# A change to a kernel

A Trainium2 kernel in raw Bass. Each change is traced through the code before it is run; then its result is given, and at the end why.

## The inputs

From the reference program:

~~~python
kernel_name = 'mk_xattn_ffn_d1_seqx_r8_b5b2c8'
~~~

The reference program's inputs, by name, type and shape:

~~~text
x: float32 [8, 128, 512]
ctx_4096: float32 [8, 128, 512]
pos_BxS2: int32 [8, 128]
mask_BxSxS2_ik0: int32 [8, 128, 128]
L0_xattn_Wq: float32 [512, 4096]
L0_xattn_Wk: float32 [512, 1024]
L0_xattn_Wv: float32 [512, 1024]
L0_xattn_Wo: float32 [4096, 512]
L0_ffn_router_weight: float32 [64, 512]
L0_ffn_router_bias: float32 [64]
L0_ffn_expert_bias: float32 [64, 512]
~~~

## The kernel

This version passes the check below. Parts that the changes do not touch are left out, as marked.

~~~python
from contextlib import ExitStack
import numpy as np
import concourse.bass as bass
from concourse import mybir
F32 = mybir.dt.float32
F32R = mybir.dt.float32r
BF16 = mybir.dt.bfloat16
I32 = mybir.dt.int32
ALU = mybir.AluOpType
ACT = mybir.ActivationFunctionType
X_AXIS = mybir.AxisListType.X
B, S, E = 8, 128, 512
KV, GH, D = 8, 4, 128
NX, TOP = 64, 8
MAX_POS, THETA = 512, 10000.0
EPS = 1e-5
SCALE = float(D) ** -0.5
MASKED = -(2.0**100)
P = 128
W = 512
C = E // P
T = B * S
HALF = D // 2
HB = W // S
NH = T // W
KB = KV // GH
STEPS = KV * B
QT = KV * NH * GH
AHEAD = 7
FIRST = 2
U_K = 0
U_V = U_K + KV * NH
U_Q = U_V + KB * B
X_AFTER = 5
KEYS = [(0, 0), (1, 0), (0, 1), (1, 1)] + [(g, half) for g in range(2, KV) for half in range(NH)]
RA, RB = 2, 4
A_Q = KV
B_O = KB * C
FF = 4
WK = 4
def xattn_ffn(nc, x, ctx, pos, mask, rope, wq, wk, wv, wo, router, router_bias, expert_bias, out):
    with ExitStack() as stack:
        kib = 1024
        base = -(-nc.sbuf_base // 32) * 32
        def at(name, cols, dt, offset, parts=P):
            return nc.alloc_sbuf_tensor_at(name, [parts] + cols, dt, offset=base + int(offset * kib))
        def bank(name):
            return stack.enter_context(nc.psum_tensor(name, [P, W], F32))
        def sem(name):
            return stack.enter_context(nc.semaphore(name))
        xT_hi = at("xT_hi", [C, T], F32R, 0)
        xT_lo = at("xT_lo", [C, T], F32R, 16)
        resid = at("resid", [B, E], F32, 32)
        cosT = at("cosT", [T], F32, 48)
        sinT = at("sinT", [T], F32, 52)
        mask_bias = at("mask_bias", [B, S], BF16, 56)
        kT = at("kT", [KV, T], F32, 58)
        values = at("values", [B, KV * D], F32, 90)
        table = at("table", [B, 2 * D], F32, 90)
        mask_in = at("mask_in", [B, S], I32, 98)
        ctx_in = at("ctx_in", [C, T], F32, 74)
        ff_x = at("ff_x", [FF, E], F32, 58)
        ff_xT = at("ff_xT", [E], F32, 66)
# ... lines 64 to 68 left out
        ff_keptT = at("ff_keptT", [S], F32, 73, NX)
        wv_hi = [at("wv0_hi", [C, W], F32R, 122), at("wv1_hi", [C, W], F32R, 138)]
        wv_lo = [at("wv0_lo", [C, W], F32R, 130), at("wv1_lo", [C, W], F32R, 146)]
        wq_hi = at("wq_hi", [GH, C, D], F32R, 122)
        wq_lo = at("wq_lo", [GH, C, D], F32R, 130)
        wk_hi = at("wk_hi", [WK, C, D], F32R, 138)
        wk_lo = at("wk_lo", [WK, C, D], F32R, 146)
        qT = at("qT", [2, GH, W], F32, 138)
        ctxT_hi = at("ctxT_hi", [C, T], F32R, 154)
        ctxT_lo = at("ctxT_lo", [C, T], F32R, 170)
        wo_hi = at("wo_hi", [GH, E], F32R, 154)
# ... lines 80 to 87 left out
        ring_a = at("ring_a", [RA, W], F32, 186)
        ring_b = at("ring_b", [RB, W], F32, 190)
        rot = at("rot", [2, W], F32, 198)
        x_norm = at("x_norm", [2, E], F32, 198)
        ident = at("ident", [P], F32, 202)
        routerT = at("routerT", [C, NX], F32, 202.5)
        ebias = at("ebias", [E], F32, 203.5, NX)
        ones = at("ones", [P], F32, 206.75, 1)
        rbias = at("rbias", [NX], F32, 205.5, 1)
# ... lines 97 to 100 left out
        x_stats = at("x_stats", [B, 6], F32, 206)
        x_mv = at("x_mv", [B, 2], F32, 206.1875)
        x_var = at("x_var", [B], F32, 206.25)
        x_rstd = at("x_rstd", [B], F32, 206.28125)
        power = at("power", [B], F32, 206.3125)
# ... lines 106 to 119 left out
        proj = [bank("proj0"), bank("proj1")]
        score = [bank("score0"), bank("score1")]
        probT = bank("probT")
        attnT = bank("attnT")
        outp = [bank("outp0"), bank("outp1")]
        key_banks = proj + outp
        table_bank = [score[0], score[1], probT, attnT]
        mixes = [[(proj[1], slice(0, E))]] * (B - 2) + [[(score[1], slice(0, E))],
                                                        [(score[0], slice(0, E // 2)), (probT, slice(E // 2, E))]]
        x_bank = [probT, attnT]
# ... lines 130 to 136 left out
        dma_router = sem("dma_router")
        dma_ffn = sem("dma_ffn")
        dma_out = [sem("dma_out0"), sem("dma_out1")]
        ident_done = sem("ident_done")
        ones_done = sem("ones_done")
        power_done = sem("power_done")
        pos_wrapped = sem("pos_wrapped")
        pos_summed = sem("pos_summed")
        pos_done = sem("pos_done")
        x_counted = sem("x_counted")
        x_averaged = sem("x_averaged")
        var_done = sem("var_done")
        rstd_done = sem("rstd_done")
        norm_done = sem("norm_done")
        mask_done = sem("mask_done")
        table_ps = sem("table_ps")
        table_done = sem("table_done")
        proj_done = sem("proj_done")
        ctx_hi = sem("ctx_hi")
        ctx_lo = sem("ctx_lo")
        x_ps = sem("x_ps")
        x_hi = sem("x_hi")
        x_lo = sem("x_lo")
        proj_free = sem("proj_free")
        rot_done = sem("rot_done")
        sin_done = sem("sin_done")
        rope_done = sem("rope_done")
        a_hi = sem("a_hi")
        a_lo = sem("a_lo")
        b_hi = sem("b_hi")
        b_lo = sem("b_lo")
# ... lines 168 to 203 left out
        f_added = sem("f_added")
        f_out = sem("f_out")
        def projection_bank(u):
            return key_banks[u % len(key_banks)] if u < U_V else proj[u % 2]
        block = stack.enter_context(nc.Block())
        def wait_ring(eng, sems, r, ring):
            r0, g, per = r if isinstance(r, tuple) else (r, 0, 0)
            eng.wait_ge(sems[r0 % ring], 16 * (r0 // ring + 1) + g * (16 * per // ring))
        def heads(tile):
            return tile.rearrange("p (h k) -> p h k", h=GH)
        def chunks(tile):
            return tile.rearrange("p (c k) -> p c k", c=C)
        @block.sync
        def _(sp):
            def load_wo(g, h):
                sp.wait_ge(b_lo, B_O - RB + h + 1 + g * GH)
                sp.dma_start(ring_b[:, h, :], wo[bass.ds(g * (GH * D) + h * D, D), :]).then_inc(dma_b[h % RB], 16)
            def load_wq(g, h):
                sp.wait_ge(a_lo, A_Q - RA + h + 1 + g * GH)
                sp.dma_start(ring_a[:, h % RA, :], wq[bass.ds(g * (GH * P) + h * P, P), :]).then_inc(dma_a[h % RA], 16)
            def load_wv(i):
                half, c = i // C, i % C
                sp.dma_start(ring_b[:, i % RB, :], wv[c * P:(c + 1) * P, half * W:(half + 1) * W]).then_inc(dma_b[i % RB], 16)
            for half in range(NH):
                sp.dma_start(ring_a[:, half, :], wk[half]).then_inc(dma_a[half], 16)
                for c in range(C):
                    cols = slice(half * W, (half + 1) * W)
                    sp.dma_start(ctx_in[:, c, cols], ctx[c * P:(c + 1) * P, cols]).then_inc(dma_ctx[half * C + c], 16)
            for r in range(RA, KV):
                sp.wait_ge(a_lo, r - RA + 1)
                sp.dma_start(ring_a[:, r % RA, :], wk[r]).then_inc(dma_a[r % RA], 16)
                if r == RA + 1:
                    sp.wait_ge(dma_table[B - 1], 16)
                    for half in range(NH):
                        rows = slice(half * HB, (half + 1) * HB)
                        sp.dma_start(resid[:, rows, :], x[rows].rearrange("b s e -> s b e")).then_inc(dma_x[half], 16)
                if r == RA + 2:
                    sp.dma_start(mask_in[:, :, :], mask).then_inc(dma_mask, 16)
                    sp.dma_start(routerT[:, :, :], router).then_inc(dma_router, 16)
                    sp.dma_start(ebias[:, :], expert_bias).then_inc(dma_ffn, 16)
                    sp.dma_start(rbias[:, :], router_bias.unsqueeze(0)).then_inc(dma_ffn, 16)
                if r == RA + 3:
                    for i in range(RB):
                        load_wv(i)
            for i in range(RB, KB * C):
                sp.wait_ge(b_lo, i - RB + 1)
                load_wv(i)
            load_wq(0, 0)
            load_wq(0, 1)
            for h in range(GH):
                load_wo(0, h)
            load_wq(0, 2)
            load_wq(0, 3)
            load_wq(1, 0)
            load_wq(1, 1)
            def stream(g):
                for h in range(GH):
                    load_wo(g + 1, h)
                load_wq(g + 1, 2)
                load_wq(g + 1, 3)
# ... lines 264 to 268 left out
            for b in range(B):
                for i, (_, cols) in enumerate(mixes[b]):
                    sp.wait_ge(f_out, b + i + 1)
                    sp.dma_start(out[b, :, cols], ff_out[:, b % 2, cols]).then_inc(dma_out[b % 2], 16)
            for i, stored in enumerate(dma_out):
                sp.wait_ge(stored, 16 * sum(len(mixes[b]) for b in range(i, B, 2)))
        @block.gpsimd
        def _(pool):
            def rotate(k, half):
                k0, g, per = k
                pool.wait_ge(rot_done, k0 + 1 + g * per)
                pool.tensor_tensor(rot[:, k0 % 2, :], rot[:, k0 % 2, :], sinT[:, half * W:(half + 1) * W],
                                   ALU.mult).then_inc(sin_done, 1)
            def lo_a(dst, hi, slot, count):
                pool.wait_ge(a_hi, count)
                pool.tensor_tensor(dst, chunks(ring_a[:, slot, :]), hi.bitcast(F32), ALU.subtract).then_inc(a_lo, 1)
            def lo_b(dst, hi, slot, count):
                pool.wait_ge(b_hi, count)
                pool.tensor_tensor(dst, ring_b[:, slot, :], hi.bitcast(F32), ALU.subtract).then_inc(b_lo, 1)
            pool.memset(ident[:, :], 0.0).then_inc(ident_done, 1)
            pool.memset(power[:, :], -0.5).then_inc(power_done, 1)
            pool.memset(ones[:, :], 1.0).then_inc(ones_done, 1)
            pool.wait_ge(ident_done, 1)
            pool.affine_select(out=ident[:, :], in_=ident[:, :], compare_op=ALU.not_equal, fill=1.0, base=0,
                               pattern=[[-1, P]], channel_multiplier=1).then_inc(ident_done, 1)
            pool.wait_ge(pos_done, 1)
            for b in range(B):
                pool.indirect_dma_start(table[:, b, :], None, rope,
                                        bass.IndirectOffsetOnAxis(ap=pos_idx[:, b:b + 1], axis=0),
                                        bounds_check=MAX_POS - 1).then_inc(dma_table[b], 16)
            for k, (g, half) in enumerate(KEYS):
                if g == 0:
                    pool.wait_ge(table_done, 2 * (half + 1))
                rotate((k, 0, 0), half)
                if k % NH == NH - 1:
                    i = k // NH
                    if i + 2 < KV:
                        lo_a(wk_lo[:, (i + 2) % WK], wk_hi[:, (i + 2) % WK], i % RA, i + 3)
                    if 3 <= i < 3 + C:
                        lo_b(wv_lo[0][:, i - 3, :], wv_hi[0][:, i - 3, :], (i - 3) % RB, i - 2)
            pool.wait_ge(power_done, 1)
            pool.wait_ge(var_done, 1)
            pool.tensor_tensor(x_rstd[:, :], x_var[:, :], power[:, :], ALU.pow).then_inc(rstd_done, 1)
            for i in range(C, 2 * C):
                lo_b(wv_lo[1][:, i - C, :], wv_hi[1][:, i - C, :], i % RB, i + 1)
            for h in range(GH):
                lo_a(wq_lo[:, h], wq_hi[:, h], h % RA, A_Q + h + 1)
            def soften(p, count):
                pool.wait_ge(rsum_done, count)
                pool.tensor_tensor(probs[:, p], probs[:, p], rsum[:, p, :].unsqueeze(2).broadcast_to([P, GH, S]),
                                   ALU.mult).then_inc(soft_done, 1)
            def lo_v(g, b, first):
                n = b + g * B
                pool.wait_ge(vhi_done, n + 1)
                if not (first and b < 2):
                    pool.wait_ge(pv_done, n - 1)
                pool.tensor_tensor(v_lo[:, b % 2, :], values[:, b, bass.ds(g * D, D)], v_hi[:, b % 2, :].bitcast(F32),
                                   ALU.subtract).then_inc(vlo_done, 1)
            for j in range(AHEAD):
                rotate((KV * NH + j, 0, 0), j // GH % NH)
# ... lines 329 to 351 left out
            def ffn(b):
                if b >= 3:
                    ffn_add(b - 3)
                if 1 <= b < B + 1:
                    ffn_rstd(b - 1)
            def ffn_rstd(b):
                pool.wait_ge(f_var, b + 1)
                if b >= 1:
                    pool.wait_ge(f_x, b)
                pool.tensor_tensor(ff_rstd[:, :], ff_var[:, :], power[:, 0:1], ALU.pow).then_inc(f_rstd, 1)
            def ffn_add(b):
                pool.wait_ge(f_scaled, b + 1)
                pool.tensor_tensor(resid[:, b, :], ff_x[:, b % FF, :], resid[:, b, :], ALU.add).then_inc(f_added, 1)
# ... lines 365 to 374 left out
        def _(act):
            def swap_halves(u, k):
                u0, k0, g, per = u[0], k, u[1], u[2]
                bank = projection_bank(u0)
                act.wait_ge(proj_done, u0 + 1 + g * per)
                if k0 >= 2:
                    act.wait_ge(rope_done, k0 - 1 + g * per)
                act.activation(rot[0:HALF, k0 % 2, :], bank[HALF:P, :], ACT.Copy)
                act.activation(rot[HALF:P, k0 % 2, :], bank[0:HALF, :], ACT.Copy).then_inc(rot_done, 1)
            def hi_a(dst, slot):
                act.activation(dst, chunks(ring_a[:, slot, :]), ACT.Copy).then_inc(a_hi, 1)
            def hi_b(dst, slot):
                act.activation(dst, ring_b[:, slot, :], ACT.Copy).then_inc(b_hi, 1)
            def hi_x(b):
                act.wait_ge(x_ps, b + 1)
                act.activation(xT_hi[:, :, b * S:(b + 1) * S], chunks(x_bank[b % 2][:, :]), ACT.Copy).then_inc(x_hi, 1)
            act.dma_start(pos_in[:, :], pos).then_inc(dma_pos, 16)
            act.wait_ge(power_done, 1)
            act.activation(warm[:, :], power[:, 0:1], ACT.Exp)
            def copy_table(half):
                for kind, dst in enumerate((cosT, sinT)):
                    i = 2 * half + kind
                    act.wait_ge(table_ps, i + 1)
                    act.activation(dst[:, half * W:(half + 1) * W], table_bank[i][:, :], ACT.Copy).then_inc(table_done, 1)
            for half in range(NH):
                wait_ring(act, dma_a, half, RA)
                hi_a(wk_hi[:, half], half)
                for c in range(C):
                    cols = slice(half * W, (half + 1) * W)
                    act.wait_ge(dma_ctx[half * C + c], 16)
                    act.activation(ctxT_hi[:, c, cols], ctx_in[:, c, cols], ACT.Copy).then_inc(ctx_hi, 1)
            for k in range(KV * NH):
                swap_halves((U_K + k, 0, 0), k)
                if 1 <= k <= NH:
                    copy_table(k - 1)
                if k % NH == NH - 1:
                    i = k // NH
                    if i + 2 < KV:
                        wait_ring(act, dma_a, i + 2, RA)
                        hi_a(wk_hi[:, (i + 2) % WK], i % RA)
                    if 3 <= i < 3 + C:
                        wait_ring(act, dma_b, i - 3, RB)
                        hi_b(wv_hi[0][:, i - 3, :], (i - 3) % RB)
            for i in range(C, 2 * C):
                wait_ring(act, dma_b, i, RB)
                hi_b(wv_hi[1][:, i - C, :], i % RB)
            for b in range(B - GH):
                hi_x(b)
            act.wait_ge(proj_done, U_V + B)
            for h in range(GH):
                wait_ring(act, dma_a, A_Q + h, RA)
                hi_a(wq_hi[:, h], h % RA)
                hi_x(B - GH + h)
            def exps(p, count, first=False):
                act.wait_ge(max_done, count)
                if not first:
                    act.wait_ge(pt_done, count - FIRST)
                for h in range(GH):
                    last = act.activation(probs[:, p, h, :], heads(score[p][:, :])[:, h, :], ACT.Exp,
                                          bias=negmax[:, p, h:h + 1], accum_out=sums[:, p, h:h + 1])
                last.then_inc(exp_done, 1)
            def hi_v(g, b, first):
                if not (first and b < 2):
                    act.wait_ge(pv_done, b + g * B - 1)
                act.activation(v_hi[:, b % 2, :], values[:, b, bass.ds(g * D, D)], ACT.Copy).then_inc(vhi_done, 1)
            def hi_p(n, first):
                act.wait_ge(pt_done, n + 1)
                if not first:
                    act.wait_ge(pv_done, n)
                act.activation(pT_hi[:, :], probT[:, :], ACT.Copy).then_inc(pt_hi, 1)
            def hi_wo(g, h):
                wait_ring(act, dma_b, (B_O + h, g, GH), RB)
                hi_b(wo_hi[:, h, :], h)
# ... lines 448 to 496 left out
            def ffn_xT(b):
                act.wait_ge(f_xT, b + 1)
                if b >= 1:
                    act.wait_ge(f_logit, b)
                act.activation(ff_xT[:, :], proj[0][:, :], ACT.Copy).then_inc(f_xTs, 1)
            def ffn_scale(b):
                act.wait_ge(f_wsum, b + 1)
                act.activation(ff_x[:, b % FF, :], ff_x[:, b % FF, :], ACT.Copy,
                               scale=ff_wsum[:, b % 2:b % 2 + 1]).then_inc(f_scaled, 1)
            def ffn_exp(b):
                act.wait_ge(f_max, b + 1)
                if b >= 1:
                    act.wait_ge(f_prob, b)
                act.activation(ff_exp[:, :], proj[0][:, 0:NX], ACT.Exp, bias=ff_negmax[:, :],
                               accum_out=ff_sum[:, :]).then_inc(f_exp, 1)
            def ffn_kept(b):
                act.wait_ge(f_keptT, b + 1)
                if b >= 1:
                    act.wait_ge(f_mix, b)
                act.activation(ff_keptT[:, :], mixes[b][0][0][0:NX, 0:S], ACT.Copy).then_inc(f_keptTs, 1)
# ... lines 517 to 532 left out
        def _(dve):
            def times_cos(u, k, g, per, dst, half):
                dve.wait_ge(rot_done, k + 1 + g * per)
                dve.tensor_tensor(dst, projection_bank(u)[:, :], cosT[:, half * W:(half + 1) * W],
                                  ALU.mult).then_inc(proj_free, 1)
            def add_rotated(u, k, g, per, dst):
                dve.wait_ge(sin_done, k + 1 + g * per)
                dve.wait_ge(proj_free, u + 1 + g * per)
                dve.tensor_tensor(dst, dst, rot[:, k % 2, :], ALU.add).then_inc(rope_done, 1)
            dve.wait_ge(dma_pos, 16)
            dve.tensor_scalar(pos_wrap[:, :], pos_in[:, :], 0.0, float(MAX_POS), ALU.is_lt, ALU.mult).then_inc(pos_wrapped, 1)
            dve.wait_ge(pos_wrapped, 1)
            dve.tensor_tensor(pos_sum[:, :], pos_in[:, :], pos_wrap[:, :], ALU.add).then_inc(pos_summed, 1)
            dve.wait_ge(pos_summed, 1)
            dve.tensor_scalar(pos_idx[:, :], pos_sum[:, :], 0.0, float(MAX_POS - 1), ALU.max, ALU.min).then_inc(pos_done, 1)
            for half in range(NH):
                dve.wait_ge(a_hi, half + 1)
                dve.tensor_tensor(wk_lo[:, half], chunks(ring_a[:, half, :]), wk_hi[:, half].bitcast(F32), ALU.subtract).then_inc(a_lo, 1)
                for c in range(C):
                    cols = slice(half * W, (half + 1) * W)
                    dve.wait_ge(ctx_hi, half * C + c + 1)
                    dve.tensor_tensor(ctxT_lo[:, c, cols], ctx_in[:, c, cols], ctxT_hi[:, c, cols].bitcast(F32),
                                      ALU.subtract).then_inc(ctx_lo, 1)
            for k, (g, half) in enumerate(KEYS):
                dst = kT[:, g, half * W:(half + 1) * W]
                if g == 0:
                    dve.wait_ge(table_done, 2 * (half + 1))
                times_cos(U_K + k, k, 0, 0, dst, half)
                add_rotated(U_K + k, k, 0, 0, dst)
                if k % NH == NH - 1:
                    b = k // NH
                    if b % HB == 0:
                        dve.wait_ge(dma_x[b // HB], 16)
                    dve.bn_stats(x_stats[:, b, :], resid[:, b, :]).then_inc(x_counted, 1)
                if k == KV:
                    dve.wait_ge(dma_mask, 16)
                    dve.tensor_scalar(mask_bias[:, :, :], mask_in[:, :, :], 0.0, MASKED, ALU.is_equal, ALU.mult).then_inc(mask_done, 1)
            def copy_values(i):
                half, b = i // B, i % B
                dve.wait_ge(proj_done, U_V + i + 1)
                dve.tensor_copy(values[:, b, half * W:(half + 1) * W], proj[i % 2][:, :]).then_inc(proj_free, 1)
            def normalise_x(b):
                if b >= 2:
                    dve.wait_ge(x_ps, b - 1)
                dve.tensor_scalar(x_norm[:, b % 2, :], resid[:, b, :], x_mv[:, b, 0:1], x_rstd[:, b:b + 1],
                                  ALU.subtract, ALU.mult).then_inc(norm_done, 1)
            def lo_x(b):
                rows = slice(b * S, (b + 1) * S)
                dve.wait_ge(x_hi, b + 1)
                dve.tensor_tensor(xT_lo[:, :, rows], chunks(x_bank[b % 2][:, :]), xT_hi[:, :, rows].bitcast(F32),
                                  ALU.subtract).then_inc(x_lo, 1)
            for i in range(KB * B):
                copy_values(i)
                if i == 0:
                    dve.wait_ge(x_counted, B)
                    for b in range(B):
                        dve.bn_aggr(x_mv[:, b, :], x_stats[:, b, :]).then_inc(x_averaged, 1)
                    dve.wait_ge(x_averaged, B)
                    dve.tensor_scalar(x_var[:, :], x_mv[:, :, 1], EPS, None, ALU.add).then_inc(var_done, 1)
                if i == X_AFTER - 2:
                    dve.wait_ge(rope_done, KV * NH)
                    dve.wait_ge(rstd_done, 1)
                if 0 <= i - X_AFTER + 2 < B:
                    normalise_x(i - X_AFTER + 2)
                if 0 <= i - X_AFTER - 1 < B:
                    lo_x(i - X_AFTER - 1)
            def rope_query(b0, g, part):
                j = b0
                half = j // GH
                dst = qT[:, half % 2, j % GH, :]
                if part == 0:
                    times_cos(U_Q + j, KV * NH + j, g, B, dst, half % NH)
                else:
                    add_rotated(U_Q + j, KV * NH + j, g, B, dst)
            def mask_scores(p, b, count):
                dve.wait_ge(qk_done, count)
                dve.scalar_tensor_tensor(heads(score[p][:, :]), heads(score[p][:, :]), SCALE,
                                         mask_bias[:, b, :].unsqueeze(1).broadcast_to([P, GH, S]),
                                         ALU.mult, ALU.add).then_inc(masked, 1)
            def row_max(p, count, first=False):
                dve.wait_ge(masked, count)
                if not first:
                    dve.wait_ge(exp_done, count - 2)
                dve.tensor_reduce(negmax[:, p, :], heads(score[p][:, :]), X_AXIS, ALU.max, negate=True).then_inc(max_done, 1)
            def invert_sums(p, count, first=False):
                dve.wait_ge(exp_done, count)
                if not first:
                    dve.wait_ge(soft_done, count - 2)
                dve.reciprocal(rsum[:, p, :], sums[:, p, :]).then_inc(rsum_done, 1)
# ... lines 622 to 630 left out
            def accumulate(b, count, first):
                dve.wait_ge(o_done, count * GH)
                if not first:
                    dve.wait_ge(acc_done, count - B)
                dve.tensor_tensor(resid[:, b, :], resid[:, b, :], outp[b % 2][:, :], ALU.add).then_inc(acc_done, 1)
            def lo_p(n, first=False):
                dve.wait_ge(pt_hi, n + 1)
                if not first:
                    dve.wait_ge(pv_done, n)
                dve.tensor_tensor(pT_lo[:, :], probT[:, :], pT_hi[:, :].bitcast(F32), ALU.subtract).then_inc(pt_lo, 1)
            def lo_o(n, first=False):
                dve.wait_ge(ot_hi, n + 1)
                if not first:
                    dve.wait_ge(o_done, n * GH)
                dve.tensor_tensor(oT_lo[:, :], attnT[:, :], oT_hi[:, :].bitcast(F32), ALU.subtract).then_inc(ot_lo, 1)
# ... lines 646 to 702 left out
            def ffn_norm(b):
                dve.wait_ge(f_rstd, b + 1)
                if b >= FF:
                    dve.wait_ge(f_xT, b - FF + 1)
                    dve.wait_ge(f_added, b - FF + 1)
                dve.tensor_scalar(ff_x[:, b % FF, :], resid[:, b, :], ff_mv[:, 0:1], ff_rstd[:, :],
                                  ALU.subtract, ALU.mult).then_inc(f_x, 1)
            def ffn_max(b):
                dve.wait_ge(f_logit, b + 1)
                if b >= 1:
                    dve.wait_ge(f_exp, b)
                dve.tensor_reduce(ff_negmax[:, :], proj[0][:, 0:NX], X_AXIS, ALU.max, negate=True).then_inc(f_max, 1)
# ... lines 715 to 756 left out
        def _(pe):
            def pair(ps, operands, start, stop):
                s_hi, s_lo, m_hi, m_lo = operands
                pe.matmul(ps, s_hi, m_hi, start=start, stop=False)
                pe.matmul(ps, s_hi, m_lo, start=False, stop=False)
                return pe.matmul(ps, s_lo, m_hi, start=False, stop=stop)
            def three(ps, pairs):
                for i, operands in enumerate(pairs):
                    last = pair(ps, operands, i == 0, i == len(pairs) - 1)
                return last
            def transpose_table(half):
                for b in range(half * HB, (half + 1) * HB):
                    pe.wait_ge(dma_table[b], 16)
                for kind in range(2):
                    i = 2 * half + kind
                    for b in range(HB):
                        last = pe.transpose(table_bank[i][:, b * S:(b + 1) * S], table[:, half * HB + b, kind * D:(kind + 1) * D],
                                            ident[:, :])
                    last.then_inc(table_ps, 1)
            for k, (g, half) in enumerate(KEYS):
                u = U_K + k
                if g < 2 or half == 0:
                    pe.wait_ge(a_lo, g + 1)
                if k >= len(key_banks):
                    pe.wait_ge(proj_free, u - len(key_banks) + 1)
                cols = slice(half * W, (half + 1) * W)
                for c in range(C):
                    if g == 0:
                        pe.wait_ge(ctx_lo, half * C + c + 1)
                    last = pair(projection_bank(u)[:, :], (wk_hi[:, g % WK, c, :], wk_lo[:, g % WK, c, :],
                                                           ctxT_hi[:, c, cols], ctxT_lo[:, c, cols]), c == 0, c == C - 1)
                last.then_inc(proj_done, 1)
                if k == 1:
                    pe.wait_ge(ident_done, 2)
                if 1 <= k <= NH:
                    transpose_table(k - 1)
            for i in range(KB * B):
                half, b = i // B, i % B
                if b == 0:
                    pe.wait_ge(b_lo, (half + 1) * C)
                u = U_V + i
                pe.wait_ge(proj_free, u - 1 if i >= 2 else u - len(key_banks) + 1)
                rows = slice(b * S, (b + 1) * S)
                three(proj[u % 2][:, :], [(ctxT_hi[:, c, rows], ctxT_lo[:, c, rows],
                                           wv_hi[half][:, c, :], wv_lo[half][:, c, :]) for c in range(C)]).then_inc(proj_done, 1)
                t = i - X_AFTER
                if 0 <= t < B:
                    pe.wait_ge(norm_done, t + 1)
                    if t == 0:
                        pe.wait_ge(table_done, 2 * NH)
                    if t >= 2:
                        pe.wait_ge(x_lo, t - 1)
                    for c in range(C):
                        last = pe.transpose(x_bank[t % 2][:, c * P:(c + 1) * P], x_norm[:, t % 2, c * P:(c + 1) * P], ident[:, :])
                    last.then_inc(x_ps, 1)
            def project_query(b0, g):
                h, half = b0 % GH, b0 // GH % NH
                if half == 0:
                    pe.wait_ge(a_lo, A_Q + b0 // B * GH + h + 1 + g * GH)
                pe.wait_ge(proj_free, U_Q + b0 - 1 + g * B)
                cols = slice(half * W, (half + 1) * W)
                three(proj[b0 % 2][:, :], [(wq_hi[:, h, c, :], wq_lo[:, h, c, :],
                                            xT_hi[:, c, cols], xT_lo[:, c, cols]) for c in range(C)]).then_inc(proj_done, 1)
            def scores(b0, g, first=False):
                p, b = b0 % 2, b0 % B
                half = b0 // HB
                pe.wait_ge(rope_done, KV * NH + (half + 1) * GH + g * B)
                if not first:
                    pe.wait_ge(exp_done, b0 - 1 + g * B)
# ... lines 826 to 903 left out
            def ffn_mix(b):
                pe.wait_ge(f_keptTs, b + 1)
                for bank, cols in mixes[b]:
                    pe.matmul(bank[:, cols], ff_keptT[:, :], ebias[:, cols], start=True, stop=True).then_inc(f_mix, 1)
# ... lines 908 to 930 left out
def rope_table():
    inv = (np.float32(1.0) / np.float32(THETA) ** (np.arange(0, D, 2, dtype=np.float32) / np.float32(D))).astype(np.float32)
    angle = np.arange(MAX_POS, dtype=np.float32)[:, None] * inv[None, :]
    cos, sin = np.cos(angle), np.sin(angle)
    return np.concatenate([cos, cos, -sin, sin], axis=1).astype(np.float32)
def kernel(x, ctx_4096, pos_BxS2, mask_BxSxS2_ik0, L0_xattn_Wq, L0_xattn_Wk, L0_xattn_Wv, L0_xattn_Wo,
# ... lines 937 to 939 left out
    def tiled(w, n):
        return w.reshape(C, P, n, D).transpose(2, 1, 0, 3).reshape(n, P, C * D)
# ... lines 942 to 948 left out
        "wk": tiled(np.asarray(L0_xattn_Wk), KV),
# ... lines 950 to 957 left out
    ins = [nc.dram_tensor(k, a.shape, mybir.dt.from_np(a.dtype), kind="ExternalInput").ap() for k, a in arrays.items()]
    out = nc.dram_tensor("out", (B, S, E), F32, kind="ExternalOutput").ap()
# ... lines 960 to 962 left out
~~~

## The check

Each version is built for the chip and then run in the instruction-level simulator with its race detector on. The run must end, and the outputs must be finite and agree with the reference within bounds. A version can fail by a data race, a semaphore race, a deadlock, NaN or inf, wrong values, a read of memory that it has not written, or a refusal by the build. The simulator fills memory that was never written with NaN and refuses most reads of bytes that still belong to an earlier tile.

## Change 1, to the kernel above

~~~diff
--- before.py
+++ after.py
@@ -28,11 +28,13 @@
 QT = KV * NH * GH
 AHEAD = 7
 FIRST = 2
-U_K = 0
-U_V = U_K + KV * NH
-U_Q = U_V + KB * B
-X_AFTER = 5
-KEYS = [(0, 0), (1, 0), (0, 1), (1, 1)] + [(g, half) for g in range(2, KV) for half in range(NH)]
+U_V = 0
+U_K = U_V + KB * B
+U_Q = U_K + KV * NH
+TABLE_AFTER = 5, 7
+X_AFTER = 10
+WARM = 10
+KEYS = [(g, half) for g in range(KV) for half in range(NH)]
 RA, RB = 2, 4
 A_Q = KV
 B_O = KB * C
@@ -56,8 +58,8 @@
         mask_bias = at("mask_bias", [B, S], BF16, 56)
         kT = at("kT", [KV, T], F32, 58)
         values = at("values", [B, KV * D], F32, 90)
-        table = at("table", [B, 2 * D], F32, 90)
-        mask_in = at("mask_in", [B, S], I32, 98)
+        table = at("table", [B, 2 * D], F32, 58)
+        mask_in = at("mask_in", [B, S], I32, 66)
         ctx_in = at("ctx_in", [C, T], F32, 74)
         ff_x = at("ff_x", [FF, E], F32, 58)
         ff_xT = at("ff_xT", [E], F32, 66)
@@ -69,11 +71,11 @@
         ff_keptT = at("ff_keptT", [S], F32, 73, NX)
         wv_hi = [at("wv0_hi", [C, W], F32R, 122), at("wv1_hi", [C, W], F32R, 138)]
         wv_lo = [at("wv0_lo", [C, W], F32R, 130), at("wv1_lo", [C, W], F32R, 146)]
-        wq_hi = at("wq_hi", [GH, C, D], F32R, 122)
-        wq_lo = at("wq_lo", [GH, C, D], F32R, 130)
-        wk_hi = at("wk_hi", [WK, C, D], F32R, 138)
-        wk_lo = at("wk_lo", [WK, C, D], F32R, 146)
-        qT = at("qT", [2, GH, W], F32, 138)
+        wk_hi = at("wk_hi", [WK, C, D], F32R, 122)
+        wk_lo = at("wk_lo", [WK, C, D], F32R, 130)
+        qT = at("qT", [2, GH, W], F32, 122)
+        wq_hi = at("wq_hi", [GH, C, D], F32R, 138)
+        wq_lo = at("wq_lo", [GH, C, D], F32R, 146)
         ctxT_hi = at("ctxT_hi", [C, T], F32R, 154)
         ctxT_lo = at("ctxT_lo", [C, T], F32R, 170)
         wo_hi = at("wo_hi", [GH, E], F32R, 154)
@@ -122,7 +124,7 @@
         probT = bank("probT")
         attnT = bank("attnT")
         outp = [bank("outp0"), bank("outp1")]
-        key_banks = proj + outp
+        early_banks = proj + outp
         table_bank = [score[0], score[1], probT, attnT]
         mixes = [[(proj[1], slice(0, E))]] * (B - 2) + [[(score[1], slice(0, E))],
                                                         [(score[0], slice(0, E // 2)), (probT, slice(E // 2, E))]]
@@ -137,6 +139,7 @@
         dma_router = sem("dma_router")
         dma_ffn = sem("dma_ffn")
         dma_out = [sem("dma_out0"), sem("dma_out1")]
+        warm_done = sem("warm_done")
         ident_done = sem("ident_done")
         ones_done = sem("ones_done")
         power_done = sem("power_done")
@@ -204,7 +207,7 @@
         f_added = sem("f_added")
         f_out = sem("f_out")
         def projection_bank(u):
-            return key_banks[u % len(key_banks)] if u < U_V else proj[u % 2]
+            return early_banks[u % len(early_banks)] if u < U_Q else proj[u % 2]
         block = stack.enter_context(nc.Block())
         def wait_ring(eng, sems, r, ring):
             r0, g, per = r if isinstance(r, tuple) else (r, 0, 0)
@@ -224,30 +227,31 @@
             def load_wv(i):
                 half, c = i // C, i % C
                 sp.dma_start(ring_b[:, i % RB, :], wv[c * P:(c + 1) * P, half * W:(half + 1) * W]).then_inc(dma_b[i % RB], 16)
-            for half in range(NH):
-                sp.dma_start(ring_a[:, half, :], wk[half]).then_inc(dma_a[half], 16)
-                for c in range(C):
-                    cols = slice(half * W, (half + 1) * W)
-                    sp.dma_start(ctx_in[:, c, cols], ctx[c * P:(c + 1) * P, cols]).then_inc(dma_ctx[half * C + c], 16)
+            def load_ctx(half, c):
+                cols = slice(half * W, (half + 1) * W)
+                sp.dma_start(ctx_in[:, c, cols], ctx[c * P:(c + 1) * P, cols]).then_inc(dma_ctx[half * C + c], 16)
+            def load_x(half):
+                rows = slice(half * HB, (half + 1) * HB)
+                sp.dma_start(resid[:, rows, :], x[rows].rearrange("b s e -> s b e")).then_inc(dma_x[half], 16)
+            for c in range(C):
+                load_ctx(0, c)
+                load_wv(c)
+            for c in range(C):
+                load_ctx(1, c)
+            load_x(0)
+            for i in range(RB, KB * C):
+                sp.wait_ge(b_lo, i - RB + 1)
+                load_wv(i)
+            load_x(1)
+            for r in range(RA):
+                sp.dma_start(ring_a[:, r, :], wk[r]).then_inc(dma_a[r], 16)
+            sp.dma_start(mask_in[:, :, :], mask).then_inc(dma_mask, 16)
+            sp.dma_start(routerT[:, :, :], router).then_inc(dma_router, 16)
+            sp.dma_start(ebias[:, :], expert_bias).then_inc(dma_ffn, 16)
+            sp.dma_start(rbias[:, :], router_bias.unsqueeze(0)).then_inc(dma_ffn, 16)
             for r in range(RA, KV):
                 sp.wait_ge(a_lo, r - RA + 1)
                 sp.dma_start(ring_a[:, r % RA, :], wk[r]).then_inc(dma_a[r % RA], 16)
-                if r == RA + 1:
-                    sp.wait_ge(dma_table[B - 1], 16)
-                    for half in range(NH):
-                        rows = slice(half * HB, (half + 1) * HB)
-                        sp.dma_start(resid[:, rows, :], x[rows].rearrange("b s e -> s b e")).then_inc(dma_x[half], 16)
-                if r == RA + 2:
-                    sp.dma_start(mask_in[:, :, :], mask).then_inc(dma_mask, 16)
-                    sp.dma_start(routerT[:, :, :], router).then_inc(dma_router, 16)
-                    sp.dma_start(ebias[:, :], expert_bias).then_inc(dma_ffn, 16)
-                    sp.dma_start(rbias[:, :], router_bias.unsqueeze(0)).then_inc(dma_ffn, 16)
-                if r == RA + 3:
-                    for i in range(RB):
-                        load_wv(i)
-            for i in range(RB, KB * C):
-                sp.wait_ge(b_lo, i - RB + 1)
-                load_wv(i)
             load_wq(0, 0)
             load_wq(0, 1)
             for h in range(GH):
@@ -296,23 +300,24 @@
                 pool.indirect_dma_start(table[:, b, :], None, rope,
                                         bass.IndirectOffsetOnAxis(ap=pos_idx[:, b:b + 1], axis=0),
                                         bounds_check=MAX_POS - 1).then_inc(dma_table[b], 16)
+            pool.wait_ge(b_lo, C)
+            for i in range(C, 2 * C):
+                lo_b(wv_lo[1][:, i - C, :], wv_hi[1][:, i - C, :], i % RB, i + 1)
+            pool.wait_ge(power_done, 1)
+            pool.wait_ge(var_done, 1)
+            pool.tensor_tensor(x_rstd[:, :], x_var[:, :], power[:, :], ALU.pow).then_inc(rstd_done, 1)
+            for r in range(WK):
+                lo_a(wk_lo[:, r], wk_hi[:, r], r % RA, r + 1)
             for k, (g, half) in enumerate(KEYS):
                 if g == 0:
                     pool.wait_ge(table_done, 2 * (half + 1))
                 rotate((k, 0, 0), half)
-                if k % NH == NH - 1:
-                    i = k // NH
-                    if i + 2 < KV:
-                        lo_a(wk_lo[:, (i + 2) % WK], wk_hi[:, (i + 2) % WK], i % RA, i + 3)
-                    if 3 <= i < 3 + C:
-                        lo_b(wv_lo[0][:, i - 3, :], wv_hi[0][:, i - 3, :], (i - 3) % RB, i - 2)
-            pool.wait_ge(power_done, 1)
-            pool.wait_ge(var_done, 1)
-            pool.tensor_tensor(x_rstd[:, :], x_var[:, :], power[:, :], ALU.pow).then_inc(rstd_done, 1)
-            for i in range(C, 2 * C):
-                lo_b(wv_lo[1][:, i - C, :], wv_hi[1][:, i - C, :], i % RB, i + 1)
-            for h in range(GH):
-                lo_a(wq_lo[:, h], wq_hi[:, h], h % RA, A_Q + h + 1)
+                if half == NH - 1 and g + WK < KV:
+                    r = g + WK
+                    lo_a(wk_lo[:, r % WK], wk_hi[:, r % WK], r % RA, r + 1)
+                elif half == NH - 1:
+                    h = g + WK - KV
+                    lo_a(wq_lo[:, h], wq_hi[:, h], h % RA, A_Q + h + 1)
             def soften(p, count):
                 pool.wait_ge(rsum_done, count)
                 pool.tensor_tensor(probs[:, p], probs[:, p], rsum[:, p, :].unsqueeze(2).broadcast_to([P, GH, S]),
@@ -396,35 +401,42 @@
                     i = 2 * half + kind
                     act.wait_ge(table_ps, i + 1)
                     act.activation(dst[:, half * W:(half + 1) * W], table_bank[i][:, :], ACT.Copy).then_inc(table_done, 1)
+            def hi_ctx(half, c):
+                cols = slice(half * W, (half + 1) * W)
+                act.wait_ge(dma_ctx[half * C + c], 16)
+                act.activation(ctxT_hi[:, c, cols], ctx_in[:, c, cols], ACT.Copy).then_inc(ctx_hi, 1)
+            def hi_wv(i):
+                wait_ring(act, dma_b, i, RB)
+                hi_b(wv_hi[i // C][:, i % C, :], i % RB)
+            def hi_wk(r):
+                wait_ring(act, dma_a, r, RA)
+                hi_a(wk_hi[:, r % WK], r % RA)
+            for c in range(C):
+                hi_ctx(0, c)
+                hi_wv(c)
+            for c in range(C):
+                hi_ctx(1, c)
+            for i in range(C, 2 * C):
+                hi_wv(i)
             for half in range(NH):
-                wait_ring(act, dma_a, half, RA)
-                hi_a(wk_hi[:, half], half)
-                for c in range(C):
-                    cols = slice(half * W, (half + 1) * W)
-                    act.wait_ge(dma_ctx[half * C + c], 16)
-                    act.activation(ctxT_hi[:, c, cols], ctx_in[:, c, cols], ACT.Copy).then_inc(ctx_hi, 1)
-            for k in range(KV * NH):
+                copy_table(half)
+            act.wait_ge(proj_done, U_V + B)
+            for r in range(RA):
+                hi_wk(r)
+            for b in range(U_K - X_AFTER):
+                hi_x(b)
+                if b < RA:
+                    hi_wk(RA + b)
+            for k, (g, half) in enumerate(KEYS):
                 swap_halves((U_K + k, 0, 0), k)
-                if 1 <= k <= NH:
-                    copy_table(k - 1)
-                if k % NH == NH - 1:
-                    i = k // NH
-                    if i + 2 < KV:
-                        wait_ring(act, dma_a, i + 2, RA)
-                        hi_a(wk_hi[:, (i + 2) % WK], i % RA)
-                    if 3 <= i < 3 + C:
-                        wait_ring(act, dma_b, i - 3, RB)
-                        hi_b(wv_hi[0][:, i - 3, :], (i - 3) % RB)
-            for i in range(C, 2 * C):
-                wait_ring(act, dma_b, i, RB)
-                hi_b(wv_hi[1][:, i - C, :], i % RB)
-            for b in range(B - GH):
-                hi_x(b)
-            act.wait_ge(proj_done, U_V + B)
-            for h in range(GH):
-                wait_ring(act, dma_a, A_Q + h, RA)
-                hi_a(wq_hi[:, h], h % RA)
-                hi_x(B - GH + h)
+                if U_K + k - X_AFTER < B:
+                    hi_x(U_K + k - X_AFTER)
+                if half == NH - 1 and g + WK < KV:
+                    hi_wk(g + WK)
+                elif half == NH - 1:
+                    h = g + WK - KV
+                    wait_ring(act, dma_a, A_Q + h, RA)
+                    hi_a(wq_hi[:, h], h % RA)
             def exps(p, count, first=False):
                 act.wait_ge(max_done, count)
                 if not first:
@@ -539,38 +551,29 @@
                 dve.wait_ge(sin_done, k + 1 + g * per)
                 dve.wait_ge(proj_free, u + 1 + g * per)
                 dve.tensor_tensor(dst, dst, rot[:, k % 2, :], ALU.add).then_inc(rope_done, 1)
+            dve.memset(rot[:, 0, :], 0.0).then_inc(warm_done, 1)
             dve.wait_ge(dma_pos, 16)
             dve.tensor_scalar(pos_wrap[:, :], pos_in[:, :], 0.0, float(MAX_POS), ALU.is_lt, ALU.mult).then_inc(pos_wrapped, 1)
             dve.wait_ge(pos_wrapped, 1)
             dve.tensor_tensor(pos_sum[:, :], pos_in[:, :], pos_wrap[:, :], ALU.add).then_inc(pos_summed, 1)
             dve.wait_ge(pos_summed, 1)
             dve.tensor_scalar(pos_idx[:, :], pos_sum[:, :], 0.0, float(MAX_POS - 1), ALU.max, ALU.min).then_inc(pos_done, 1)
-            for half in range(NH):
-                dve.wait_ge(a_hi, half + 1)
-                dve.tensor_tensor(wk_lo[:, half], chunks(ring_a[:, half, :]), wk_hi[:, half].bitcast(F32), ALU.subtract).then_inc(a_lo, 1)
-                for c in range(C):
-                    cols = slice(half * W, (half + 1) * W)
-                    dve.wait_ge(ctx_hi, half * C + c + 1)
-                    dve.tensor_tensor(ctxT_lo[:, c, cols], ctx_in[:, c, cols], ctxT_hi[:, c, cols].bitcast(F32),
-                                      ALU.subtract).then_inc(ctx_lo, 1)
-            for k, (g, half) in enumerate(KEYS):
-                dst = kT[:, g, half * W:(half + 1) * W]
-                if g == 0:
-                    dve.wait_ge(table_done, 2 * (half + 1))
-                times_cos(U_K + k, k, 0, 0, dst, half)
-                add_rotated(U_K + k, k, 0, 0, dst)
-                if k % NH == NH - 1:
-                    b = k // NH
-                    if b % HB == 0:
-                        dve.wait_ge(dma_x[b // HB], 16)
-                    dve.bn_stats(x_stats[:, b, :], resid[:, b, :]).then_inc(x_counted, 1)
-                if k == KV:
-                    dve.wait_ge(dma_mask, 16)
-                    dve.tensor_scalar(mask_bias[:, :, :], mask_in[:, :, :], 0.0, MASKED, ALU.is_equal, ALU.mult).then_inc(mask_done, 1)
+            def lo_ctx(half, c):
+                cols = slice(half * W, (half + 1) * W)
+                dve.wait_ge(ctx_hi, half * C + c + 1)
+                dve.tensor_tensor(ctxT_lo[:, c, cols], ctx_in[:, c, cols], ctxT_hi[:, c, cols].bitcast(F32),
+                                  ALU.subtract).then_inc(ctx_lo, 1)
+            for c in range(C):
+                lo_ctx(0, c)
+                dve.wait_ge(b_hi, c + 1)
+                dve.tensor_tensor(wv_lo[0][:, c, :], ring_b[:, c, :], wv_hi[0][:, c, :].bitcast(F32),
+                                  ALU.subtract).then_inc(b_lo, 1)
+            for c in range(C):
+                lo_ctx(1, c)
             def copy_values(i):
                 half, b = i // B, i % B
                 dve.wait_ge(proj_done, U_V + i + 1)
-                dve.tensor_copy(values[:, b, half * W:(half + 1) * W], proj[i % 2][:, :]).then_inc(proj_free, 1)
+                dve.tensor_copy(values[:, b, half * W:(half + 1) * W], projection_bank(U_V + i)[:, :]).then_inc(proj_free, 1)
             def normalise_x(b):
                 if b >= 2:
                     dve.wait_ge(x_ps, b - 1)
@@ -581,21 +584,38 @@
                 dve.wait_ge(x_hi, b + 1)
                 dve.tensor_tensor(xT_lo[:, :, rows], chunks(x_bank[b % 2][:, :]), xT_hi[:, :, rows].bitcast(F32),
                                   ALU.subtract).then_inc(x_lo, 1)
+            def x_stage(u):
+                if 0 <= u - X_AFTER + 2 < B:
+                    normalise_x(u - X_AFTER + 2)
+                if 0 <= u - X_AFTER - 1 < B:
+                    lo_x(u - X_AFTER - 1)
             for i in range(KB * B):
                 copy_values(i)
-                if i == 0:
+                if i in (4, 7):
+                    half = 0 if i == 4 else 1
+                    dve.wait_ge(dma_x[half], 16)
+                    for b in range(half * HB, (half + 1) * HB):
+                        dve.bn_stats(x_stats[:, b, :], resid[:, b, :]).then_inc(x_counted, 1)
+                if i == 7:
                     dve.wait_ge(x_counted, B)
                     for b in range(B):
                         dve.bn_aggr(x_mv[:, b, :], x_stats[:, b, :]).then_inc(x_averaged, 1)
                     dve.wait_ge(x_averaged, B)
                     dve.tensor_scalar(x_var[:, :], x_mv[:, :, 1], EPS, None, ALU.add).then_inc(var_done, 1)
                 if i == X_AFTER - 2:
-                    dve.wait_ge(rope_done, KV * NH)
                     dve.wait_ge(rstd_done, 1)
-                if 0 <= i - X_AFTER + 2 < B:
-                    normalise_x(i - X_AFTER + 2)
-                if 0 <= i - X_AFTER - 1 < B:
-                    lo_x(i - X_AFTER - 1)
+                x_stage(U_V + i)
+                if i == KB * B - 3:
+                    dve.wait_ge(dma_mask, 16)
+                    dve.tensor_scalar(mask_bias[:, :, :], mask_in[:, :, :], 0.0, MASKED, ALU.is_equal, ALU.mult).then_inc(mask_done, 1)
+            dve.wait_ge(mask_done, 1)
+            for k, (g, half) in enumerate(KEYS):
+                dst = kT[:, g, half * W:(half + 1) * W]
+                if g == 0:
+                    dve.wait_ge(table_done, 2 * (half + 1))
+                times_cos(U_K + k, k, 0, 0, dst, half)
+                add_rotated(U_K + k, k, 0, 0, dst)
+                x_stage(U_K + k)
             def rope_query(b0, g, part):
                 j = b0
                 half = j // GH
@@ -773,42 +793,62 @@
                         last = pe.transpose(table_bank[i][:, b * S:(b + 1) * S], table[:, half * HB + b, kind * D:(kind + 1) * D],
                                             ident[:, :])
                     last.then_inc(table_ps, 1)
+            pe.wait_ge(warm_done, 1)
+            for i in range(WARM):
+                pe.matmul(attnT[:, 0:P], rot[:, 0, 0:P], rot[:, 0, 0:P], start=True, stop=True)
+            early = range(len(early_banks))
+            for c in range(C):
+                pe.wait_ge(ctx_hi, c + 1)
+                pe.wait_ge(b_hi, c + 1)
+                for b in early:
+                    pe.matmul(projection_bank(U_V + b)[:, :], ctxT_hi[:, c, b * S:(b + 1) * S], wv_hi[0][:, c, :],
+                              start=c == 0, stop=False)
+                pe.wait_ge(ctx_lo, c + 1)
+                for b in early:
+                    pe.matmul(projection_bank(U_V + b)[:, :], ctxT_lo[:, c, b * S:(b + 1) * S], wv_hi[0][:, c, :],
+                              start=False, stop=False)
+                pe.wait_ge(b_lo, c + 1)
+                for b in early:
+                    last = pe.matmul(projection_bank(U_V + b)[:, :], ctxT_hi[:, c, b * S:(b + 1) * S], wv_lo[0][:, c, :],
+                                     start=False, stop=c == C - 1)
+                    if c == C - 1:
+                        last.then_inc(proj_done, 1)
+            def transpose_x(b):
+                pe.wait_ge(norm_done, b + 1)
+                if b == 0:
+                    pe.wait_ge(table_done, 2 * NH)
+                if b >= 2:
+                    pe.wait_ge(x_lo, b - 1)
+                for c in range(C):
+                    last = pe.transpose(x_bank[b % 2][:, c * P:(c + 1) * P], x_norm[:, b % 2, c * P:(c + 1) * P], ident[:, :])
+                last.then_inc(x_ps, 1)
+            for i in range(len(early_banks), KB * B):
+                half, b = i // B, i % B
+                u = U_V + i
+                if b == 0:
+                    pe.wait_ge(b_lo, (half + 1) * C)
+                if i == HB:
+                    pe.wait_ge(ctx_lo, 2 * C)
+                pe.wait_ge(proj_free, u - len(early_banks) + 1)
+                rows = slice(b * S, (b + 1) * S)
+                three(projection_bank(u)[:, :], [(ctxT_hi[:, c, rows], ctxT_lo[:, c, rows],
+                                                  wv_hi[half][:, c, :], wv_lo[half][:, c, :]) for c in range(C)]).then_inc(proj_done, 1)
+                if i == TABLE_AFTER[0]:
+                    pe.wait_ge(ident_done, 2)
+                if i in TABLE_AFTER:
+                    transpose_table(TABLE_AFTER.index(i))
+                if 0 <= u - X_AFTER < B:
+                    transpose_x(u - X_AFTER)
             for k, (g, half) in enumerate(KEYS):
                 u = U_K + k
-                if g < 2 or half == 0:
+                if half == 0:
                     pe.wait_ge(a_lo, g + 1)
-                if k >= len(key_banks):
-                    pe.wait_ge(proj_free, u - len(key_banks) + 1)
+                pe.wait_ge(proj_free, u - len(early_banks) + 1)
                 cols = slice(half * W, (half + 1) * W)
-                for c in range(C):
-                    if g == 0:
-                        pe.wait_ge(ctx_lo, half * C + c + 1)
-                    last = pair(projection_bank(u)[:, :], (wk_hi[:, g % WK, c, :], wk_lo[:, g % WK, c, :],
-                                                           ctxT_hi[:, c, cols], ctxT_lo[:, c, cols]), c == 0, c == C - 1)
-                last.then_inc(proj_done, 1)
-                if k == 1:
-                    pe.wait_ge(ident_done, 2)
-                if 1 <= k <= NH:
-                    transpose_table(k - 1)
-            for i in range(KB * B):
-                half, b = i // B, i % B
-                if b == 0:
-                    pe.wait_ge(b_lo, (half + 1) * C)
-                u = U_V + i
-                pe.wait_ge(proj_free, u - 1 if i >= 2 else u - len(key_banks) + 1)
-                rows = slice(b * S, (b + 1) * S)
-                three(proj[u % 2][:, :], [(ctxT_hi[:, c, rows], ctxT_lo[:, c, rows],
-                                           wv_hi[half][:, c, :], wv_lo[half][:, c, :]) for c in range(C)]).then_inc(proj_done, 1)
-                t = i - X_AFTER
-                if 0 <= t < B:
-                    pe.wait_ge(norm_done, t + 1)
-                    if t == 0:
-                        pe.wait_ge(table_done, 2 * NH)
-                    if t >= 2:
-                        pe.wait_ge(x_lo, t - 1)
-                    for c in range(C):
-                        last = pe.transpose(x_bank[t % 2][:, c * P:(c + 1) * P], x_norm[:, t % 2, c * P:(c + 1) * P], ident[:, :])
-                    last.then_inc(x_ps, 1)
+                three(projection_bank(u)[:, :], [(wk_hi[:, g % WK, c, :], wk_lo[:, g % WK, c, :],
+                                                  ctxT_hi[:, c, cols], ctxT_lo[:, c, cols]) for c in range(C)]).then_inc(proj_done, 1)
+                if 0 <= u - X_AFTER < B:
+                    transpose_x(u - X_AFTER)
             def project_query(b0, g):
                 h, half = b0 % GH, b0 // GH % NH
                 if half == 0:
~~~

### Trace

1. The diff in order.
- Constants: units renumber to U_V=0, U_K=16, U_Q=32; X_AFTER=10, TABLE_AFTER=(5,7), WARM=10; KEYS becomes g-major.
- SBUF: `table` moves to 58, `mask_in` to 66; wk moves to 122/130, wq to 138/146, `qT` to 122.
- `key_banks` becomes `early_banks`, now used for u<32; `warm_done` is new.
- sync: ctx and wv load first, then x, wk, mask, router.
- gpsimd: lo_b for wv half 1, then rstd, then lo_a for wk, then rotates with further lo_a.
- scalar: ctx/wv casts, `copy_table`, wk casts, hi_x 0 to 5, then the key loop with the remaining hi_x.
- vector: a memset of `rot`; ctx/wv lo parts; values with statistics and `x_stage`; mask; then keys with `x_stage`.
- tensor: warm-up matmuls on `attnT`, four interleaved value units, the other values with table and x transposes, then keys with the last x transposes.

2. Does the warm-up read unwritten bytes or disturb a bank? `dve.memset(rot[:, 0, :], 0.0)` precedes `pe.wait_ge(warm_done, 1)`, and both matmul operands are F32 in SBUF, with 128 columns. The output is `attnT[:, 0:P]`, rewritten later by PE transposes; the Trainium skill's tensor engine page says matmuls start and complete in program order. The first later write of slot 0 is `normalise_x(0)` on vector, after proj_done 9, so after the warm reads. Closed.

3. Do the four interleaved units keep their groups apart? Units 0 to 3 use proj0, proj1, outp0, outp1, one bank each. `start=c == 0` falls on the first matmul in each bank, and `stop` on the last product at c=3. Four proj_done increments follow in order. Waits are ctx_hi, b_hi, ctx_lo, b_lo at c+1, one producer step each. `i == HB` is 4, the first later unit, and it waits ctx_lo 8, covering rows of batches 4 to 7. Sound.

4. Two engines increment b_lo. Vector gives 1 to 4; gpsimd does `pool.wait_ge(b_lo, C)` before 5 to 8, so no value is ambiguous. SP reloads ring_b slot i-4 at b_lo = i-3: the vector subtract that raised it had already waited for the scalar cast, so both readers are done. a_lo now has gpsimd alone.

5. Can start-up hang? PE unit 5 needs proj_free 2, unit 8 needs b_lo 8. Scalar casts wv 4 to 7 before `copy_table`, so gpsimd reaches 8. Vector at i=7 needs dma_x[1]; SP loads it after b_lo 4. Vector at i=8 needs rstd_done, which follows var_done (i=7) and b_lo. PE unit 10 needs norm_done 1 and table_done 4; table_ps 2 and 4 come at units 5 and 7. Scalar's hi_wk(2), hi_wk(3) need a_lo 1 and 2, which gpsimd raises after rstd. No cycle.

6. New addresses. wk at 122 to 138 overlays wv half 0: `act.wait_ge(proj_done, U_V + B)` holds the first wk cast until all eight half-0 units finish. wq at 138 overlays wv half 1, first cast at g=4 after proj_done 26; all 16 value units precede. `table` fills 58 to 66 (8 KiB), `mask_in` 66 to 70, `ctx_in` 74 to 90, all under kT. kT writes follow table_done and `dve.wait_ge(mask_done, 1)`; ctx_in's readers are finished by then as ctx_lo 8 preceded unit 4. These overlays close.

7. PSUM banks for keys: unit 16 waits proj_free 13, so unit 12 in proj0 has been copied out. Key unit k frees through times_cos, which itself waits rot_done, so scalar's read is also over. The first query unit, u=32 in proj0, waits proj_free 31, past unit 28. Closed.

8. One overlay was not moved: `rot = at("rot", [2, W], F32, 198)` and `x_norm = at("x_norm", [2, E], F32, 198)`. Both hold 2 slots of 2 KiB, so rot slot p is exactly x_norm slot p. The removed code kept them apart with `dve.wait_ge(rope_done, KV * NH)`, when keys came first. Now x comes first, so the last x transposes must precede the keys' first rot writes. Does that hold?

9. Trips. Vector runs normalise_x(u-8): u=8 gives b=0, u=14 gives b=6 into slot 0, u=15 gives b=7 into slot 1. PE runs transpose_x(u-10): u=10 gives b=0, u=15 gives b=5, u=16 gives b=6, u=17 gives b=7. Thus b=6 and b=7 are transposed inside the key loop, after the key projection of the same trip.

10. Scalar at k=0: before it, `for b in range(U_K - X_AFTER)` covers hi_x 0 to 5, with x_ps up to 6. Then `swap_halves((U_K + k, 0, 0), k)` waits proj_done 17; k0=0 skips the rope_done wait. It writes `rot[0:HALF, 0, :]` and `rot[HALF:P, 0, :]`. Only afterwards comes hi_x(6), which waits x_ps 7.

11. proj_done 17 is raised by the last matmul of PE unit 16. PE then issues transpose_x(6), which reads `x_norm[:, 0, ...]`, the very bytes scalar is writing. Its waits, norm_done 7 and x_lo 5, place it after vector's write and say nothing of scalar's swap. No semaphore makes scalar wait for x_ps 7 before the swap. The read and the write are unordered.

12. The writer side is loose as well: PE unit 16 waits only proj_free 13 and unit 15's transpose needs only norm_done 6, so proj_done 17 does not imply normalise_x(6), issued after copy 14. Scalar's rot write and vector's x_norm write to slot 0 are unordered too. At k=1, proj_done 18 releases the swap into slot 1; hi_x(6) before it proves only x_ps 7, while transpose_x(7) reads slot 1 after unit 17's projection. The same fault recurs.

13. Could anything else close it? Gpsimd's multiply in `rot` and vector's add come later than the swap. PE cannot be ahead, since the transpose sits after the increment in its queue. Bodies of scores, step and the omitted ffn helpers are not printed, but they come later.

14. Ranking: the x_norm/rot overlap at key 0 is unordered on every schedule, since no chain links transpose_x(6) to the swap; lost x rows and wrong queries would be its value consequence, but the race detector should meet the access pair first. No deadlock or build obstacle was found. The forecast is a data race.

Verdict before the run: it fails with a data race (chance of passing: 4 in 100).

### Result

The version failed with a data race.

~~~text
RaceCondition: Single-core race (core 0)
WRITE(rot_90) without proper synchronization with prior op READ(x_norm_91) which is PE instruction #255, but this WRITE is only synchronized with PE instructions through #254.
Prior Instruction I-3001 :  PE Matmult wait:S[x_lo]>=5 out=[dt.float32@probT_set:[[512, 128], [1, 128]]] in=[dt.float32@ident_92_set:[[128, 128], [1, 128]], dt.float32@x_norm_91_set:[[1024, 128], [1, 128]]] start_tensor_calc=True stop_tensor_calc=True is_transpose=True tile_size=(128, 128) tile_position=(0, 0) 
Current Instruction I-826 : ACT Activation wait:S[proj_done]>=17 out=[dt.float32@rot_90_set:[[1024, 64], [1, 512]]] in=[dt.float32@proj0_set+32768:[[512, 64], [1, 512]], 0, 1, 0] func=ActivationFunctionType.Copy 
~~~

## Trying a fix

Step 11 found this fault: activation I-826 writes `rot_90` at `proj_done` 17, unordered with PE #255's read of `x_norm_91`; step 12 adds slot 1. Scalar must pass `x_ps` 7 and 8 before those swaps; `hi_x` already waits for them, so it goes first.

~~~diff
--- before.py
+++ after.py
@@ -429,7 +429,7 @@
                     hi_wk(RA + b)
             for k, (g, half) in enumerate(KEYS):
-                swap_halves((U_K + k, 0, 0), k)
                 if U_K + k - X_AFTER < B:
                     hi_x(U_K + k - X_AFTER)
+                swap_halves((U_K + k, 0, 0), k)
                 if half == NH - 1 and g + WK < KV:
                     hi_wk(g + WK)
~~~

Each first write of a `rot` slot now follows the last transpose of that `x_norm` slot, and through `norm_done` its write too. The new risk is a cycle: `transpose_x(7)` needs `x_lo` 6, which vector gives after key 0's rotation; that needs only `x_ps` 7, whose `x_lo` 5 comes from value trip 15. It closes without a cycle. A later fault in left-out lines remains possible. Chance of passing: 88 in 100.

The patched version passed the check.

The run confirms that the race is gone and that no deadlock replaced it, for the checker; the patched version was not run on a chip. The patch cures the fault. It gives up the overlap of the first two swaps with the last two x transposes and puts their `hi_x` casts first too; `act.wait_ge(x_ps, U_K + k - X_AFTER + 1)` before those swaps would spare the casts. Two wordings in the forecast are false. "Each first write of a `rot` slot" holds for the swaps: the warm-up `memset` writes slot 0 earlier. "needs only `x_ps` 7" leaves out `proj_done` 17 and `table_done` 2, neither of which closes a cycle.

## Why change 1 failed

The deciding rule comes from the Trainium skill's overview: engines run in parallel and synchronize only through semaphores, so an increment on a compute instruction orders the compute that stands before it in its engine's queue, not what follows. On a chip too, scalar could overwrite x rows before PE reads them. Before the change, vector's wait for all the rotations put every use of `rot` by the keys ahead of the first normalise.

The trace in hindsight. The forecast was right; steps 8 to 11 decided it.

Step 12 is false in part: "unit 15's transpose needs only norm_done 6". For b=5, `transpose_x` also waits `x_lo` 4. That is `lo_x(3)`, issued by vector at u=14 after `normalise_x(6)` in the same `x_stage`, so `proj_done` 17 does follow `normalise_x(6)`, and the claimed second race with vector's write is absent. The step's "PE unit 16 waits only proj_free 13" also leaves out `a_lo` 1, which does not bear on this pair. Its slot 1 recurrence stands by the code, though no run showed it alone.

Step 13 says "PE cannot be ahead", which is too strong: the transpose may run before the swap, but nothing guarantees it. It sets aside left-out bodies as coming later. The pass of the patched version, which keeps every address of the change, settles for the checker the doubts closed in steps 2 to 7.

To carry over. When phases are reordered over buffers that share an address, find the last reader of the old name, and, where the first writer of the new name is on another engine, check that this writer is held, by a wait of its own or through a chain of waits, behind a semaphore raised after that read, not by an earlier instruction in the reader's queue.
